# Projecting batch 1's image-token keys on the tensor engine from a second zero-padded operand instead of loading them back from DRAM

A Trainium2 kernel in raw Bass, reviewed for correctness before it was run.

## The reference

~~~python
import numpy as np
import jax
import jax.numpy as jnp
def _softmax(x, axis=-1):
    return jax.nn.softmax(x, axis=axis)
def _gelu(x):
    return jax.nn.gelu(x, approximate=True)
def _silu(x):
    return jax.nn.silu(x)
def _sigmoid(x):
    return jax.nn.sigmoid(x)
def _layernorm(x, axis=-1, eps=1e-05):
    m = jnp.mean(x, axis=axis, keepdims=True)
    v = jnp.var(x, axis=axis, keepdims=True)
    return (x - m) / jnp.sqrt(v + eps)
def _scatter_add(tgt, idx, src, axis=0):
    return tgt.at[idx].add(src)
def _segment_sum(src, seg, n):
    return jax.ops.segment_sum(src, seg, n)
kernel_name = 'mk_xattn_seq_d1_seqx_r8_3158ad'
def setup_inputs(seed: int=0):
    np.random.seed(seed)
    _w = jnp.asarray
    def _rec_inputs():
        import jax
        import jax.numpy as jnp
        _rk = jax.random.key(seed)
        x = -0.000719 + 1.001 * jax.random.normal(jax.random.fold_in(_rk, 1), (16, 128, 160), jnp.float32)
        _lenS = 128 - jax.random.randint(jax.random.fold_in(_rk, 7), (16,), 0, max(1, 128 // 4) + 1, jnp.int32)
        _lenS2 = 128 - jax.random.randint(jax.random.fold_in(_rk, 8), (16,), 0, max(1, 128 // 4) + 1, jnp.int32)
        _ctx_2048P = jax.random.normal(jax.random.fold_in(_rk, 11), (16, 16, 256), jnp.float32)
        _ctx_2048c = jax.random.dirichlet(jax.random.fold_in(_rk, 511), 0.3 * jnp.ones((16,), jnp.float32), (16, 128))
        _ctx_2048t = jnp.einsum('bsk,bkd->bsd', _ctx_2048c, _ctx_2048P)
        _ctx_2048t = _ctx_2048t * jax.lax.rsqrt(jnp.mean(jnp.square(_ctx_2048t)) + 1e-12) * 0.953939
        ctx_2048 = 0.00257118 + 0.99863 * (_ctx_2048t + 0.3 * jax.random.normal(jax.random.fold_in(_rk, 611), (16, 128, 256), jnp.float32))
        fside_S_0 = jax.random.uniform(jax.random.fold_in(_rk, 12), (128,), jnp.float32, 0.0, 0.999706)
        return (x, ctx_2048, fside_S_0)
    x, ctx_2048, fside_S_0 = _rec_inputs()
    def _L0_xattn_setup():
        import jax, jax.numpy as jnp
        import numpy as np
        HEADS = 20
        NUM_TOKENS = 4
        IP_SCALE = 1.0
        SEM_SCALE = 0.5
        RESCALE = 1.0
        EPS = 1e-12
        def _l2norm(x, axis=-1):
            n = jnp.sqrt(jnp.sum(x * x, axis=axis, keepdims=True))
            return x / jnp.maximum(n, EPS)
        key = jax.random.key(seed)
        ks = jax.random.split(key, 10)
        B, S, C = (2, 128, 160)
        T, E = (81, 256)
        inp = {'hidden_states': jax.random.normal(ks[0], (B, S, C), jnp.float32), 'encoder_hidden_states': jax.random.normal(ks[1], (B, T, E), jnp.float32), 'spatial_mask': jax.random.uniform(ks[2], (S,), jnp.float32), 'W_q': jax.random.normal(ks[3], (C, C), jnp.float32) * C ** (-0.5), 'W_k': jax.random.normal(ks[4], (E, C), jnp.float32) * E ** (-0.5), 'W_v': jax.random.normal(ks[5], (E, C), jnp.float32) * E ** (-0.5), 'W_k_ip': jax.random.normal(ks[6], (E, C), jnp.float32) * E ** (-0.5), 'W_v_ip': jax.random.normal(ks[7], (E, C), jnp.float32) * E ** (-0.5), 'W_out': jax.random.normal(ks[8], (C, C), jnp.float32) * C ** (-0.5), 'b_out': jnp.zeros((C,), jnp.float32)}
        return inp
    _L0_xattn_all = _L0_xattn_setup()
    _L0_xattn_in = {k: v for k, v in _L0_xattn_all.items() if k in ('W_q', 'W_k', 'W_v', 'W_k_ip', 'W_v_ip', 'W_out', 'b_out')}
    del _L0_xattn_all
    return {'x': x, 'ctx_2048': ctx_2048, 'fside_S_0': fside_S_0, 'L0_xattn_W_q': _L0_xattn_in['W_q'], 'L0_xattn_W_k': _L0_xattn_in['W_k'], 'L0_xattn_W_v': _L0_xattn_in['W_v'], 'L0_xattn_W_k_ip': _L0_xattn_in['W_k_ip'], 'L0_xattn_W_v_ip': _L0_xattn_in['W_v_ip'], 'L0_xattn_W_out': _L0_xattn_in['W_out'], 'L0_xattn_b_out': _L0_xattn_in['b_out']}
def reference(x, ctx_2048, fside_S_0, L0_xattn_W_q, L0_xattn_W_k, L0_xattn_W_v, L0_xattn_W_k_ip, L0_xattn_W_v_ip, L0_xattn_W_out, L0_xattn_b_out):
    import jax
    import jax.numpy as jnp
    def _L0_xattn_ref(hidden_states, encoder_hidden_states, spatial_mask, W_q, W_k, W_v, W_k_ip, W_v_ip, W_out, b_out):
        import jax, jax.numpy as jnp
        import numpy as np
        HEADS = 20
        NUM_TOKENS = 4
        IP_SCALE = 1.0
        SEM_SCALE = 0.5
        RESCALE = 1.0
        EPS = 1e-12
        def _l2norm(x, axis=-1):
            n = jnp.sqrt(jnp.sum(x * x, axis=axis, keepdims=True))
            return x / jnp.maximum(n, EPS)
        B, S, C = hidden_states.shape
        H = HEADS
        Dh = C // H
        attn_scale = Dh ** (-0.5)
        residual = hidden_states
        text_ehs = encoder_hidden_states[:, :-NUM_TOKENS]
        ip_ehs = encoder_hidden_states[:, -NUM_TOKENS:]
        def heads(x):
            return x.reshape(B, -1, H, Dh).transpose(0, 2, 1, 3)
        q = heads(hidden_states @ W_q)
        k_t = heads(text_ehs @ W_k)
        v_t = heads(text_ehs @ W_v)
        scores_t = jnp.einsum('bhsd,bhtd->bhst', q, k_t) * attn_scale
        probs_t = jax.nn.softmax(scores_t, axis=-1)
        text_out = jnp.einsum('bhst,bhtd->bhsd', probs_t, v_t)
        text_out = text_out.transpose(0, 2, 1, 3).reshape(B, S, C)
        k_ip = heads(ip_ehs @ W_k_ip)
        v_ip = heads(ip_ehs @ W_v_ip)
        attn_scores = jnp.einsum('bhsd,bhnd->bhsn', q, k_ip) * attn_scale
        qsem = jnp.einsum('bhst,bte->bhse', probs_t, text_ehs)
        qsem = _l2norm(qsem)
        ip_n = _l2norm(ip_ehs)
        sem = jnp.einsum('bhse,bne->bhsn', qsem, ip_n)
        sem = jax.lax.stop_gradient(sem)
        fused = attn_scores + SEM_SCALE * sem
        probs_ip = jax.nn.softmax(fused, axis=-1)
        probs_ip = probs_ip * spatial_mask[None, None, :, None]
        ip_out = jnp.einsum('bhsn,bhnd->bhsd', probs_ip, v_ip)
        ip_out = ip_out.transpose(0, 2, 1, 3).reshape(B, S, C)
        out = text_out + IP_SCALE * ip_out
        out = out @ W_out + b_out
        out = out + residual
        return out / RESCALE
    x = _L0_xattn_ref(x, ctx_2048, fside_S_0, L0_xattn_W_q, L0_xattn_W_k, L0_xattn_W_v, L0_xattn_W_k_ip, L0_xattn_W_v_ip, L0_xattn_W_out, L0_xattn_b_out)
    return x
_drawn_inputs = setup_inputs
def setup_inputs(seed=0):
    import zlib
    import numpy as np
    out = dict(_drawn_inputs(seed))
    spreads = {'L0_xattn_b_out': (0.0, 0.1)}
    factors = {}
    for name, (base, spread) in spreads.items():
        noise = np.random.default_rng([zlib.crc32(name.encode()), seed]).standard_normal(out[name].shape)
        drawn = base * np.exp(spread * noise) if base else spread * noise
        out[name] = jnp.asarray(drawn.astype(out[name].dtype))
    for name, factor in factors.items():
        out[name] = (out[name] * factor).astype(out[name].dtype)
    return out
~~~

## The kernel before

This version passed the check below.

Parts that the change does not touch are left out, as marked.

~~~python
from contextlib import ExitStack
import concourse.bass as bass
from concourse import mybir
F32 = mybir.dt.float32
F32R = mybir.dt.float32r
ALU = mybir.AluOpType
ACT = mybir.ActivationFunctionType
AX_X = mybir.AxisListType.X
B, S, C = 16, 128, 160
H, D = 20, 8
T, NIP, E = 124, 4, 256
TOK = T + NIP
EC = E // 128
CH = C // 2
CR = CH + 1
HG = 4
G = H // HG
PG = HG // 2
NPAIR = H // 2
PARTED = (0, 3, 4, 5)
TAIL = 3
LAST = B - TAIL
SCALE = float(D) ** -0.5
EPS2 = 1e-24
MAIN = D + 1 + NIP + T
SMALL = 2 * (D + 1 + NIP)
RW = SMALL + T
BANK = 512
def xattn_program(nc, xT, xn, ctxT, ipT, ipn, smask, wq, wkv, wkvip, wout, ident, hmask, kip_d, vip_d, out):
    with ExitStack() as ctx:
        def sb(name, shape, dt=F32):
            return ctx.enter_context(nc.sbuf_tensor(name, shape, dt))
        def sem(name):
            return ctx.enter_context(nc.semaphore(name))
# ... lines 35 to 37 left out
        wq_scaled = sb("wq_scaled", [CH, 2, C])
        wkv_sb = sb("wkv_sb", [128, EC, 2 * C])
        wkvip_sb = sb("wkvip_sb", [128, EC, 2 * C])
        wout_sb = sb("wout_sb", [CR, 2, C])
        ident_sb = sb("ident_sb", [128, 128])
# ... lines 43 to 49 left out
        tail_rden = sb("tail_rden", [S, H])
        tail_guard = sb("tail_guard", [S, H])
        tail_clamped = sb("tail_clamped", [S, H])
        tail_rnorm = sb("tail_rnorm", [S, H])
        tail_text = sb("tail_text", [S, C])
        tail_fused = sb("tail_fused", [S, H, NIP])
        tail_centred = two(sb, "tail_centred", [S, H, NIP])
        tail_exp = two(sb, "tail_exp", [S, H, NIP])
        tail_max = sb("tail_max", [S, H])
        tail_sum = sb("tail_sum", [S, H])
        tail_rip = sb("tail_rip", [S, H])
        tail_probs = two(sb, "tail_probs", [S, H, NIP])
        tail_xn = sb("tail_xn", [S, C])
        tail_out = sb("tail_out", [S, C])
        warm = sb("warm", [128, 128])
        zip_sb = sb("zip_sb", [128, EC, TOK])
        ipT_sb = sb("ipT_sb", [128, EC, B * NIP])
        ip_sb = sb("ip_sb", [B * NIP, E])
        ip_junk = sb("ip_junk", [B * NIP, E])
        ip_ss = sb("ip_ss", [B * NIP, 3])
        ipunit = sb("ipunit", [B * NIP, E])
        ipunitT = sb("ipunitT", [128, EC, B * NIP])
        kip_split = sb("kip_split", [B * NIP, H, 2, 2, D])
        vip_sb = sb("vip_sb", [B * NIP, C])
        xT_sb = two(sb, "xT_sb", [CH, 2, S])
        xn_sb = two(sb, "xn_sb", [S, C])
        ctxT_sb = two(sb, "ctxT_sb", [128, EC, TOK])
        g_stage = sb("g_stage", [TOK, NIP + TOK])
        v_stage = sb("v_stage", [T, C])
        k_split = sb("k_split", [TOK, H, 2, 2, D], F32R)
        q_split = sb("q_split", [S, H, 2, 2, D], F32R)
# ... lines 81 to 115 left out
        def bank(name):
            return ctx.enter_context(nc.psum_tensor(name, [128, BANK], F32))
        score_ps = two(bank, "score_ps")
        probsT_ps = two(bank, "probsT_ps")
        main_ps = two(bank, "main_ps")
        pa = bank("pa")
        pb = bank("pb")
        s_ipn_in = sem("s_ipn_in")
# ... lines 124 to 127 left out
        s_const_in = sem("s_const_in")
        s_kip_out = sem("s_kip_out")
        s_vip_out = sem("s_vip_out")
        s_ctx_in = two(sem, "s_ctx_in")
        s_xT_in = two(sem, "s_xT_in")
        s_xn_in = two(sem, "s_xn_in")
        s_vrep_in = two(sem, "s_vrep_in")
        s_kip_in = sem("s_kip_in")
        s_grep = two(sem, "s_grep")
        s_kd03 = two(sem, "s_kd03")
# ... lines 138 to 150 left out
        s_tail_mm = sem("s_tail_mm")
        s_tail_stats = sem("s_tail_stats")
        s_tail_rnorm = sem("s_tail_rnorm")
        s_tail_text = sem("s_tail_text")
        s_tail_chain = sem("s_tail_chain")
        s_tail_centred = sem("s_tail_centred")
        s_tail_exp = sem("s_tail_exp")
        s_tail_probs = sem("s_tail_probs")
        s_warm = sem("s_warm")
        s_zip = sem("s_zip")
        s_zip_in = sem("s_zip_in")
        s_wk_in = sem("s_wk_in")
        s_wkip_in = sem("s_wkip_in")
        s_wvip_in = sem("s_wvip_in")
        s_k0_mm = sem("s_k0_mm")
        s_v0 = sem("s_v0")
        s_ident_r = sem("s_ident_r")
        s_fill = sem("s_fill")
        s_zeros = two(sem, "s_zeros")
        s_ipnorm = sem("s_ipnorm")
        s_iprn = sem("s_iprn")
        s_ipunit = sem("s_ipunit")
        s_ipunit_T = sem("s_ipunit_T")
        s_ipunitT = sem("s_ipunitT")
        s_ipk_mm = sem("s_ipk_mm")
        s_kip = sem("s_kip")
        s_ipv_mm = sem("s_ipv_mm")
        s_vip = sem("s_vip")
        s_wq = sem("s_wq")
        s_ctx_mm = sem("s_ctx_mm")
        s_q_mm = sem("s_q_mm")
        s_kT = sem("s_kT")
# ... lines 183 to 188 left out
        s_final_mm = sem("s_final_mm")
        s_gstage = sem("s_gstage")
        s_khi = sem("s_khi")
        s_qhi = sem("s_qhi")
# ... lines 193 to 207 left out
        s_final = sem("s_final")
        s_ipcol = sem("s_ipcol")
        s_vcopy = sem("s_vcopy")
        s_rnorm = sem("s_rnorm")
# ... lines 212 to 222 left out
        def windows(eng, window):
# ... lines 224 to 228 left out
            for w in range(B - 2, B):
                window(w, w % 2, w // 2, w)
        def has(w, lag=0, ahead=0):
            return w is None or 0 <= w - lag + ahead < B
        def has_group(w, g, lag):
            return w is None or 0 <= G * w + g - lag < G * B
        def wait(eng, s, value):
            if isinstance(value, int) and value <= 0:
                return
            eng.wait_ge(s, value)
# ... lines 239 to 241 left out
            wait(eng, s_ipprobs, 2 * (b - 2))
            wait(eng, s_ipout, 3 * (b - 3))
            eng.tensor_tensor(ip_prod[:, :, :, :], vrep[n][:, :, :, :],
                               ip_probs[:, :, :].rearrange("s h m -> s m h").unsqueeze(3).broadcast_to([S, NIP, H, D]),
                               ALU.mult).then_inc(s_ipout, 1)
            r = ip_prod[:, :, :, :].rearrange("s m h d -> s m (h d)")
            wait(eng, s_ipout, 3 * (b - 3) + 1)
            eng.tensor_tensor(ip_half[:, :, :], r[:, 0:2, :], r[:, 2:4, :], ALU.add).then_inc(s_ipout, 1)
            wait(eng, s_ipout, 3 * (b - 3) + 2)
            wait(eng, s_attn, b - 3)
            eng.tensor_tensor(ip_out[:, :], ip_half[:, 0, :], ip_half[:, 1, :], ALU.add).then_inc(s_ipout, 1)
        @block.sync
        def _(sp):
            sp.dma_start(ctxT_sb[0][:, :, 0:T], ctxT[0]).then_inc(s_ctx_in[0], 16)
            sp.wait_ge(s_zip, 1)
            sp.dma_start(zip_sb[:, :, T:TOK], ipT[:, :, 0:NIP]).then_inc(s_zip_in, 16)
            sp.dma_start(xT_sb[0][:, :, :], xT[0]).then_inc(s_xT_in[0], 16)
            sp.dma_start(ident_sb[:, :], ident).then_inc(s_ident_in, 16)
            sp.dma_start(ip_sb[:, :], ipn).then_inc(s_ipn_in, 16)
            sp.dma_start(wkv_sb[:, :, 0:C], wkv[:, :, 0:C]).then_inc(s_wv_in, 16)
            sp.dma_start(ipT_sb[:, :, :], ipT).then_inc(s_ipT_in, 16)
            sp.dma_start(wkvip_sb[:, :, C:2 * C], wkvip[:, :, C:2 * C]).then_inc(s_wvip_in, 16)
            sp.dma_start(ctxT_sb[1][:, :, 0:T], ctxT[1]).then_inc(s_ctx_in[1], 16)
            sp.dma_start(xT_sb[1][:, :, :], xT[1]).then_inc(s_xT_in[1], 16)
            sp.wait_ge(s_gstage, 1)
            sp.dma_start(main_rhs[0][:, :, D + 1:D + 1 + NIP + TOK],
                         g_stage[:, :].unsqueeze(1).broadcast_to([TOK, NPAIR, NIP + TOK])).then_inc(s_grep[0], 16)
            sp.wait_ge(s_kip, 2)
            sp.dma_start(kip_d, kip_split[:, :, :, :, :].rearrange("t h c a d -> t (h c a d)")).then_inc(s_kip_out, 16)
            sp.wait_ge(s_vip, 1)
            sp.dma_start(vip_d, vip_sb[:, :]).then_inc(s_vip_out, 16)
            sp.dma_start(smask_sb[:, :], smask).then_inc(s_const_in, 16)
            sp.dma_start(wout_sb[:, :, :], wout).then_inc(s_const_in, 16)
            sp.dma_start(hmask_sb[:, :, :], hmask).then_inc(s_hmask_in, 16)
            sp.wait_ge(s_kip_out, 16)
            sp.wait_ge(s_zeros[1], 1)
            def window(b, p, i, w):
                n = 1 - p
                if has(w) and has(w, ahead=1):
                    wait(sp, s_kT, b + 1)
                    wait(sp, s_kq4, b + 1)
                    sp.dma_start(k_split[T:TOK, :, :, :, :].rearrange("t h c a d -> t (h c a d)").bitcast(F32),
                                 kip_d[bass.ds((b + 1) * NIP, NIP), :]).then_inc(s_kip_in, 16)
                if has(w) and has(w, ahead=2):
                    wait(sp, s_ctx_mm, b + 1)
                    sp.dma_start(ctxT_sb[p][:, :, 0:T], ctxT[b + 2]).then_inc(s_ctx_in[p], 16)
                    wait(sp, s_q_mm, b + 1)
                    sp.dma_start(xT_sb[p][:, :, :], xT[b + 2]).then_inc(s_xT_in[p], 16)
                if has(w, lag=2):
                    wait(sp, s_final, b - 3)
                    sp.dma_start(xn_sb[p][:, :], xn[b - 2]).then_inc(s_xn_in[p], 16)
                    if w == 2:
                        sp.wait_ge(s_vip_out, 16)
                    if w is None or w - 2 < LAST:
                        wait(sp, s_ipout, 3 * (b - 4) + 1)
                        sp.dma_start(vrep[p][:, :, :, :].rearrange("s m h d -> s (m h d)"),
                                     bass.AP(vip_d.tensor, vip_d.offset + (b - 2) * (NIP * C),
                                             [[0, S], [1, NIP * C]])).then_inc(s_vrep_in[p], 16)
                if has(w, ahead=1):
                    wait(sp, s_scores, G * b)
                    wait(sp, s_kst03, b + 2)
# ... lines 303 to 305 left out
                    wait(sp, s_main, NPAIR * b)
                    wait(sp, s_gstage, b + 2)
                    sp.dma_start(main_rhs[n][:, :, D + 1:D + 1 + NIP + TOK],
                                 g_stage[:, :].unsqueeze(1).broadcast_to([TOK, NPAIR, NIP + TOK])).then_inc(s_grep[n], 16)
# ... lines 310 to 316 left out
            windows(sp, window)
            sp.dma_start(tail_xn[:, :], xn[B - 1]).then_inc(s_tail_xn_in, 16)
            sp.wait_ge(s_final, LAST)
            sp.dma_start(xn_sb[0][:, :], xn[B - 2]).then_inc(s_xn_in[0], 16)
            sp.wait_ge(s_final, LAST + 1)
            sp.dma_start(out[LAST], out_sb[1][:, :]).then_inc(s_store[1], 16)
            sp.wait_ge(s_final, LAST + 2)
            sp.dma_start(out[LAST + 1], out_sb[0][:, :]).then_inc(s_store[0], 16)
            sp.wait_ge(s_final, LAST + 3)
            sp.dma_start(out[LAST + 2], tail_out[:, :]).then_inc(s_tail_store, 16)
            sp.wait_ge(s_store[0], 16 * (B // 2))
            sp.wait_ge(s_store[1], 16 * (B // 2 - 1))
            sp.wait_ge(s_tail_store, 16)
        @block.gpsimd
        def _(pool):
            pool.memset(zip_sb[:, :, :], 0.0).then_inc(s_zip, 1)
            pool.memset(ctxT_sb[0][:, :, T:TOK], 0.0).then_inc(s_zip, 1)
            pool.memset(one[:, :], 1.0)
            pool.memset(exponent[:, :], -0.5).then_inc(s_fill, 1)
            for n in range(2):
                pool.memset(bass.AP(main_rhs[n], D, [[NPAIR * RW, TOK], [RW, NPAIR], [RW - 2 * D - 1, 2]]), 1.0)
            pool.memset(oT[:, :, :], 1.0).then_inc(s_fill, 1)
            pool.wait_ge(s_ipnorm, 2)
            pool.wait_ge(s_fill, 2)
            pool.tensor_tensor(ip_ss[:, 2:3], ip_ss[:, 1:2], exponent[0:B * NIP, 0:1], ALU.pow).then_inc(s_iprn, 1)
            def v_columns(n):
                r = main_rhs[n]
                vs = v_stage[:, :].rearrange("t (r a d) -> t r a d", a=2, d=D)
                ones = one[0:T, 0:1].unsqueeze(2).broadcast_to([T, NPAIR, D])
                pool.tensor_tensor(r[0:T, :, 0:D], vs[:, :, 0, :], ones, ALU.mult)
                pool.tensor_tensor(r[0:T, :, RW - D:RW], vs[:, :, 1, :], ones, ALU.mult).then_inc(s_vcopy, 1)
            pool.wait_ge(s_ipunitT, 1)
            pool.wait_ge(s_k0_mm, 1)
            for b in range(2):
                pool.tensor_copy(ctxT_sb[b][:, :, T:TOK], ipunitT[:, :, b * NIP:(b + 1) * NIP]).then_inc(s_ipcol, 1)
            pool.wait_ge(s_v0, 1)
            v_columns(0)
            pool.memset(k_diag[1][:, :, :, :].bitcast(F32), 0.0).then_inc(s_zeros[1], 1)
            def per_head(t, width):
                return t[:, :].rearrange("s (r a) -> s r a", a=2).unsqueeze(3).broadcast_to([S, NPAIR, 2, width])
            def window(b, p, i, w):
                n = 1 - p
                num = bass.AP(small[p], 0, [[NPAIR * SMALL, S], [SMALL, NPAIR], [SMALL - NIP, 2], [1, NIP]])
                v_sum = bass.AP(small[p], NIP + 1, [[NPAIR * SMALL, S], [SMALL, NPAIR], [D, 2], [1, D]])
                if has(w, lag=2):
                    wait(pool, s_rnorm, b - 1)
                    pool.tensor_tensor(fused[:, :, :].rearrange("s (r a) m -> s r a m", a=2), num,
                                       per_head(rnorm, NIP), ALU.mult).then_inc(s_fuse, 1)
                    wait(pool, s_fuse, 2 * (b - 2) + 1)
                    wait(pool, s_ipstage, b - 1)
                    pool.tensor_tensor(fused[:, :, :], fused[:, :, :], ip_stage[:, :, :], ALU.add).then_inc(s_fuse, 1)
                if has(w, lag=3):
                    ip_output(pool, b, p, i)
                if has(w, lag=2):
# ... lines 371 to 373 left out
                if has(w, lag=1):
                    wait(pool, s_max, G * b)
                    wait(pool, s_fuse, 2 * (b - 1))
                    pool.tensor_tensor(ip_stage[:, :, :], ip_score[n][:, :, :],
                                       one[:, 0:1].unsqueeze(2).broadcast_to([S, H, NIP]), ALU.mult).then_inc(s_ipstage, 1)
                if has(w) and has(w, ahead=2):
                    wait(pool, s_ctx_mm, b + 1)
                    pool.tensor_copy(ctxT_sb[p][:, :, T:TOK],
                                     ipunitT[:, :, bass.ds((b + 2) * NIP, NIP)]).then_inc(s_ipcol, 1)
                if has(w, lag=2):
                    wait(pool, s_ipmax, b - 1)
                    pool.tensor_tensor(centred[:, :, :], fused[:, :, :],
                                       ipmax[:, :].unsqueeze(2).broadcast_to([S, H, NIP]), ALU.subtract).then_inc(s_centred, 1)
                if has(w, lag=2):
# ... lines 388 to 390 left out
                    pool.tensor_tensor(ipsum[:, :], ip_exp_half[:, :, 0], ip_exp_half[:, :, 1], ALU.add).then_inc(s_ipsum, 1)
                if has(w, ahead=1):
                    wait(pool, s_khi, b + 2)
                    wait(pool, s_main, NPAIR * b)
# ... lines 395 to 432 left out
        def _(act):
            act.dma_start(wkv_sb[:, :, C:2 * C], wkv[:, :, C:2 * C]).then_inc(s_wk_in, 16)
            act.dma_start(wkvip_sb[:, :, 0:C], wkvip[:, :, 0:C]).then_inc(s_wkip_in, 16)
            act.dma_start(wq_sb[:, :, :], wq).then_inc(s_wq_in, 16)
            act.wait_ge(s_wq_in, 16)
            act.activation(wq_scaled[:, :, :], wq_sb[:, :, :], ACT.Copy, scale=SCALE).then_inc(s_wq, 1)
            act.wait_ge(s_k0_mm, 1)
            act.activation(k_split[:, :, :, 0, :], doubled(probsT_ps[0][:, 0:C]), ACT.Copy).then_inc(s_khi, 1)
            act.wait_ge(s_q_mm, 1)
            act.activation(q_split[:, :, 0, :, :], doubled(probsT_ps[1][:, 0:C]), ACT.Copy).then_inc(s_qhi, 1)
            act.wait_ge(s_kT, 1)
            act.wait_ge(s_zeros[0], 1)
            for j in range(2):
                rows = slice(32 * j, 32 * j + 32)
                last = act.activation(k_diag[0][rows, 0:G - 1, j, :], pa[rows, :].rearrange("r (g t) -> r g t", t=TOK), ACT.Copy)
                if j == 0:
                    last.then_inc(s_kd03[0], 32)
# ... lines 450 to 458 left out
            act.wait_ge(s_qlo, 1)
            act.activation(v_stage[:, :], probsT_ps[1][0:T, C:2 * C], ACT.Copy).then_inc(s_v0, 1)
            act.wait_ge(s_ctx_mm, 1)
            act.activation(g_stage[:, NIP:NIP + TOK], pa[:, 0:TOK], ACT.Copy)
            act.activation(g_stage[:, 0:NIP], pa[:, T:TOK], ACT.Copy).then_inc(s_gstage, 1)
            def transposed(t, tp):
                wait(act, s_transp, t + 1)
# ... lines 466 to 468 left out
            def window(b, p, i, w):
                n = 1 - p
                for g in range(G):
                    grp = b * G + g
                    if g == 0 and has(w, ahead=1):
                        wait(act, s_ctx_mm, b + 2)
                        wait(act, s_grep[p], 16 * (i + 1))
                        act.activation(g_stage[:, NIP:NIP + TOK], pa[:, 0:TOK], ACT.Copy)
                        act.activation(g_stage[:, 0:NIP], pa[:, T:TOK], ACT.Copy).then_inc(s_gstage, 1)
                        wait(act, s_vcopy, b + 1)
                        act.activation(v_stage[:, :], pa[0:T, TOK:TOK + C], ACT.Copy)
# ... lines 480 to 536 left out
        def _(dve):
# ... lines 538 to 556 left out
            for j in range(2, HG):
                rows = slice(32 * j, 32 * j + 32)
                dve.tensor_copy(k_diag[0][rows, 0:G - 1, j, :],
                                pa[rows, :].rearrange("r (g t) -> r g t", t=TOK)).then_inc(s_kd03[0], 16)
            dve.wait_ge(s_kq4, 1)
            for j in range(2, HG):
# ... lines 563 to 565 left out
            dve.tensor_copy(ipunitT[:, :, :].rearrange("p c t -> p (c t)"),
                            score_ps[1][:, 0:EC * B * NIP]).then_inc(s_ipunitT, 1)
            dve.wait_ge(s_kd4[0], 64)
            dve.tensor_copy(q_stack[0][:, G - 1, :], pb[:, TOK:TOK + S]).then_inc(s_st4, 1)
# ... lines 570 to 596 left out
            def window(b, p, i, w):
                n = 1 - p
                for g in range(G):
# ... lines 600 to 618 left out
                    if g == 4 and has(w, lag=3):
# ... lines 620 to 622 left out
                        dve.tensor_tensor(out_sb[n][:, :], pb[:, 0:C], xn_sb[n][:, :], ALU.add).then_inc(s_final, 1)
                    if g == 2 and w == 0:
                        dve.wait_ge(s_vipT_mm, 1)
                        kips = doubled(main_ps[0][0:B * NIP, 0:C])
# ... lines 627 to 633 left out
                    if has_group(w, g, 4):
                        norms(b, p, g)
                    if g == 1 and has(w, lag=2):
                        wait(dve, s_fuse, 2 * (b - 1))
                        dve.tensor_reduce(ipmax[:, :], fused[:, :, :], AX_X, ALU.max).then_inc(s_ipmax, 1)
                    if g == 3 and has(w, lag=3):
                        wait(dve, s_oT_tr, b - 2)
                        wait(dve, s_final_mm, b - 3)
                        dve.tensor_copy(oT[0:CH, :, :].rearrange("c a s -> c (a s)"), pb[0:CH, 0:2 * S]).then_inc(s_oT, 1)
                    if has(w):
# ... lines 644 to 648 left out
                        dve.tensor_reduce(negmax[p][:, HG * g:HG * g + HG], sc[:, :, 0:T], AX_X, ALU.max,
                                          negate=True).then_inc(s_max, 1)
                    if g == 0 and has(w, ahead=1):
                        wait(dve, s_khi, b + 2)
                        dve.tensor_tensor(k_split[0:T, :, :, 1, :], doubled(pa[0:T, TOK + C:TOK + 2 * C]),
                                          k_split[0:T, :, :, 0, :], ALU.subtract).then_inc(s_klo, 1)
            windows(dve, window)
# ... lines 656 to 705 left out
            dve.wait_ge(s_store[1], 16 * (B // 2 - 2))
            dve.tensor_tensor(out_sb[1][:, :], pa[:, 0:C], xn_sb[1][:, :], ALU.add).then_inc(s_final, 1)
            over_image_tokens(1)
            dve.wait_ge(s_tail_mm, 2)
            dve.wait_ge(s_xn_in[0], 16 * (B // 2))
            dve.wait_ge(s_store[0], 16 * (B // 2 - 1))
            dve.tensor_tensor(out_sb[0][:, :], probsT_ps[0][:, 0:C], xn_sb[0][:, :], ALU.add).then_inc(s_final, 1)
            dve.wait_ge(s_tail_mm, 3)
            dve.wait_ge(s_tail_xn_in, 16)
            dve.tensor_tensor(tail_out[:, :], probsT_ps[1][:, 0:C], tail_xn[:, :], ALU.add).then_inc(s_final, 1)
        @block.tensor
        def _(pe):
            def stacked(split, g):
                return split[:, HG * g:HG * g + HG, :, :, :].rearrange("t h a b d -> t (h a b d)")
            def project(dst, n, rhs, first, last):
                for c in range(EC):
                    mm = pe.matmul(dst, n[:, c, :], rhs(c), start=(first and c == 0), stop=(last and c == EC - 1))
                return mm
            pe.wait_ge(s_warm, 1)
            for k in range(10):
                pe.matmul(main_ps[1][:, 0:128], warm[:, :], warm[:, :], start=True, stop=True)
            pe.wait_ge(s_ctx_in[0], 16)
            pe.wait_ge(s_zip, 2)
            pe.wait_ge(s_wk_in, 16)
            project(probsT_ps[0][:, 0:C], ctxT_sb[0], lambda c: wkv_sb[:, c, C:2 * C], True, False)
            pe.wait_ge(s_zip_in, 16)
            pe.wait_ge(s_wkip_in, 16)
            project(probsT_ps[0][:, 0:C], zip_sb, lambda c: wkvip_sb[:, c, 0:C], False, True).then_inc(s_k0_mm, 1)
            pe.wait_ge(s_xT_in[0], 16)
            pe.wait_ge(s_wq, 1)
            project(probsT_ps[1][:, 0:C], xT_sb[0], lambda c: wq_scaled[:, c, :], True, True)
            pe.wait_ge(s_wv_in, 16)
            project(probsT_ps[1][:, C:2 * C], ctxT_sb[0], lambda c: wkv_sb[:, c, 0:C], True, True).then_inc(s_q_mm, 1)
            pe.wait_ge(s_klo, 1)
            pe.wait_ge(s_ident_r, 1)
            for k in range(G - 1):
                mm = pe.matmul(pa[:, k * TOK:(k + 1) * TOK], stacked(k_split, k), ident_r_sb[:, :], start=True, stop=True)
            mm.then_inc(s_kT, 1)
            pe.matmul(pb[:, 0:TOK], stacked(k_split, G - 1), ident_r_sb[:, :], start=True, stop=True)
            pe.wait_ge(s_qlo, 1)
            pe.matmul(pb[:, TOK:TOK + S], stacked(q_split, G - 1), ident_r_sb[:, :], start=True, stop=True).then_inc(s_kq4, 1)
            for k in range(G - 1):
                mm = pe.matmul(main_ps[1][:, k * S:(k + 1) * S], stacked(q_split, k), ident_r_sb[:, :], start=True, stop=True)
            mm.then_inc(s_qT, 1)
            pe.wait_ge(s_ident_in, 16)
            pe.wait_ge(s_ipunit, 1)
            for c in range(EC):
                mm = pe.transpose(score_ps[1][:, c * B * NIP:(c + 1) * B * NIP], ipunit[:, c * 128:(c + 1) * 128],
                                  ident_sb[0:B * NIP, 0:B * NIP])
# ... lines 755 to 757 left out
            for x in range(2):
                project(main_ps[0][0:B * NIP, x * C:(x + 1) * C], ipT_sb, lambda c: wkvip_sb[:, c, x * C:(x + 1) * C], True, True)
            for x in range(2):
                for c in range(EC):
                    mm = pe.matmul(main_ps[0][0:CH, 2 * C + x * TAIL * NIP:2 * C + (x + 1) * TAIL * NIP],
                                   wkvip_sb[:, c, C + x * CH:C + (x + 1) * CH], ipT_sb[:, c, LAST * NIP:B * NIP],
                                   start=(c == 0), stop=(c == EC - 1))
            mm.then_inc(s_vipT_mm, 1)
            pe.wait_ge(s_ipcol, 1)
            pe.wait_ge(s_kst03, 1)
            pe.wait_ge(s_kd03[0], 64)
            project(pa[:, 0:TOK], ctxT_sb[0], lambda c: ctxT_sb[0][:, c, :], True, True).then_inc(s_ctx_mm, 1)
            def project_gkv(b, p, i, w):
                n = 1 - p
                wait(pe, s_ctx_in[n], 16 * (i + p + 1))
                wait(pe, s_ipcol, b + 2)
                if w == 0:
                    pe.wait_ge(s_gstage, 1)
                wait(pe, s_qst03, b + 1)
                for lo, width, rhs in ((0, TOK, None), (TOK, C, 0), (TOK + C, C, C)):
                    for c in range(EC):
                        r = ctxT_sb[n][:, c, :] if rhs is None else wkv_sb[:, c, rhs:rhs + C]
                        mm = pe.matmul(pa[:, lo:lo + width], ctxT_sb[n][:, c, :], r, start=(c == 0), stop=(c == EC - 1))
                mm.then_inc(s_ctx_mm, 1)
            def transposes(b, p, g):
                tg, tb = (g - 2) % G, (p if g >= 2 else 1 - p)
                tp = (p * G + g) % 2
                wait(pe, s_exp, b * G + g - 1)
                wait(pe, s_probsT, b * G + g - 3)
                for j in range(HG):
                    mm = pe.transpose(probsT_ps[tp][0:T, j * S:(j + 1) * S], probs[tb][:, HG * tg + j, :],
                                      ident_sb[:, :])
                mm.then_inc(s_transp, 1)
            def mains(b, p, i, g, w):
# ... lines 792 to 799 left out
                for r in range(PG):
# ... lines 801 to 803 left out
                    pe.matmul(main_ps[r][:, 0:MAIN], probsT[mp][:, 2 * r, :], blk[:, RW - MAIN:RW],
                              start=True, stop=True)
                    pe.matmul(main_ps[r][:, MAIN:2 * MAIN], probsT[mp][:, 2 * r + 1, :], blk[:, 0:MAIN],
                              start=True, stop=True).then_inc(s_main, 1)
            def window(b, p, i, w):
                n = 1 - p
                for g in range(G):
                    grp = b * G + g
                    if g == 0 and has(w, ahead=1) and w != 0:
                        project_gkv(b, p, i, w)
                    if g == 3 and has(w, lag=3):
                        wait(pe, s_attn, b - 2)
                        if has(w, ahead=1):
                            wait(pe, s_qlo, b + 2)
                        wait(pe, s_final, b - 3)
# ... lines 819 to 821 left out
                    if has(w):
                        if w == 0 and g == 0:
                            pe.wait_ge(s_kst03, 1)
                            pe.wait_ge(s_ipunitT, 1)
                        if w == 0 and g == 2:
                            pe.wait_ge(s_v0, 1)
                        if g == 0:
                            wait(pe, s_kd03[p], 64 * (i + 1))
                            wait(pe, s_qst03, b + 1)
                        if g == G - 1:
                            wait(pe, s_kd4[p], 64 * (i + 1))
                        wait(pe, s_exp, grp - 1)
                        pe.matmul(score_ps[(p * G + g) % 2][:, :], q_stack[p][:, g, :],
                                  k_diag[p][:, g, :, :].rearrange("r h t -> r (h t)"), start=True,
                                  stop=True).then_inc(s_scores, 1)
                    if g == 0 and w == 0:
                        project_gkv(b, p, i, w)
                    if g == 4 and has(w, ahead=1):
                        wait(pe, s_final, b - 2)
                        wait(pe, s_qlo, b + 2)
                        pe.matmul(pb[:, 0:TOK], stacked(k_split, G - 1), ident_r_sb[:, :], start=True, stop=True)
                        pe.matmul(pb[:, TOK:TOK + S], stacked(q_split, G - 1), ident_r_sb[:, :], start=True,
                                  stop=True).then_inc(s_kq4, 1)
                    if has_group(w, g, 2):
                        transposes(b, p, g)
                    if g == 3 and has(w, lag=3):
                        if w == 3:
                            pe.wait_ge(s_const_in, 16 * 2)
                        wait(pe, s_oT, b - 2)
                        for c in range(2):
                            mm = pe.matmul(pb[:, 0:C], oT[:, c, :], wout_sb[:, c, :], start=(c == 0), stop=(c == 1))
                        mm.then_inc(s_final_mm, 1)
                    if has_group(w, g, 3):
                        mains(b, p, i, g, w)
                    if g == 0 and has(w, ahead=1):
                        if w == 0:
                            pe.wait_ge(s_kd4[0], 64)
                        wait(pe, s_xT_in[n], 16 * (i + p + 1))
                        wait(pe, s_final, b - 3)
                        wait(pe, s_st4, b + 1)
                        for c in range(2):
                            mm = pe.matmul(pb[:, 0:C], xT_sb[n][:, c, :], wq_scaled[:, c, :], start=(c == 0), stop=(c == 1))
                        mm.then_inc(s_q_mm, 1)
                    if g == 1 and has(w, ahead=1):
                        wait(pe, s_klo, b + 2)
                        wait(pe, s_kip_in, 16 * (b + 1))
                        for k in range(G - 1):
                            mm = pe.matmul(pa[:, k * TOK:(k + 1) * TOK], stacked(k_split, k), ident_r_sb[:, :],
                                           start=True, stop=True)
                        mm.then_inc(s_kT, 1)
                    if g == 2 and has(w, ahead=1):
                        wait(pe, s_qlo, b + 2)
                        wait(pe, s_kst03, b + 2)
                        for k in range(G - 1):
                            mm = pe.matmul(pa[:, k * S:(k + 1) * S], stacked(q_split, k), ident_r_sb[:, :],
                                           start=True, stop=True)
                        mm.then_inc(s_qT, 1)
            windows(pe, window)
            def turn_text(src, bank):
                for x in range(2):
                    mm = pe.transpose(bank[0:CH, x * S:(x + 1) * S], src[:, x * CH:(x + 1) * CH], ident_sb[:, :])
# ... lines 883 to 885 left out
            def project_text(k, bank):
                for x in range(2):
                    pe.matmul(bank[:, 0:C], tailT[k][:, x, :], wout_sb[:, x, :], start=(x == 0), stop=False)
            def project_probs(k, bank):
                return pe.matmul(bank[:, 0:C], tailT[k][0:H * NIP, 2, :], vw_sb[:, k, :], start=False, stop=True)
            transposes(B, 0, 0)
            pe.wait_ge(s_text, LAST + 1)
            pe.wait_ge(s_ipprobs, 2 * (LAST + 1))
            pe.wait_ge(s_final, LAST)
            turn_text(text[1], pa)
            turn_probs(ip_probs, pa).then_inc(s_tail_tr, 1)
            mains(B, 0, B // 2, 0, B)
            transposes(B, 0, 1)
# ... lines 899 to 910 left out
            pe.wait_ge(s_tail_T, 1)
            project_text(0, pa)
            pe.wait_ge(s_vw, 1)
            project_probs(0, pa).then_inc(s_tail_mm, 1)
            pe.wait_ge(s_tail_T, 2)
            pe.wait_ge(s_tail_probs, 1)
            turn_probs(tail_probs[0], score_ps[0]).then_inc(s_tail_tr, 1)
            pe.wait_ge(s_probsT, B * G)
            project_text(1, probsT_ps[0])
            pe.wait_ge(s_tail_T, 3)
            project_text(2, probsT_ps[1])
            pe.wait_ge(s_tail_T, 4)
            project_probs(1, probsT_ps[0]).then_inc(s_tail_mm, 1)
            pe.wait_ge(s_tail_probs, 2)
            turn_probs(tail_probs[1], score_ps[1]).then_inc(s_tail_tr, 1)
            pe.wait_ge(s_tail_T, 5)
            project_probs(2, probsT_ps[1]).then_inc(s_tail_mm, 1)
def kernel(x, ctx_2048, fside_S_0, L0_xattn_W_q, L0_xattn_W_k, L0_xattn_W_v, L0_xattn_W_k_ip, L0_xattn_W_v_ip,
           L0_xattn_W_out, L0_xattn_b_out):
# ... lines 930 to 943 left out
    arrays = {
        "xT": np.ascontiguousarray(x.reshape(B, S, 2, CH).transpose(0, 3, 2, 1)),
        "xn": np.ascontiguousarray(x),
        "ctxT": np.ascontiguousarray(cx[:, :T].reshape(B, T, EC, 128).transpose(0, 3, 2, 1)),
        "ipT": np.ascontiguousarray(ip.reshape(B * NIP, EC, 128).transpose(2, 1, 0)),
        "ipn": ip,
        "smask": np.ascontiguousarray(np.asarray(fside_S_0).reshape(S, 1)),
        "wq": chunks(np.asarray(L0_xattn_W_q), 2),
        "wkv": chunks(np.concatenate([wv_swapped, wk], 1), EC),
        "wkvip": chunks(np.concatenate([wkip, wvip], 1), EC),
        "wout": wout_rows,
        "ident": np.eye(128, dtype=np.float32),
        "hmask": np.ascontiguousarray(np.repeat(np.eye(H, dtype=np.float32), D, axis=0).reshape(2, CH, H).transpose(1, 0, 2)),
    }
    nc = bacc.Bacc("TRN2", target_bir_lowering=False, num_devices=1)
    args = {name: nc.dram_tensor(name, a.shape, mybir.dt.from_np(a.dtype), kind="ExternalInput").ap()
            for name, a in arrays.items()}
    kip_d = nc.dram_tensor("kip_d", (B * NIP, 4 * C), F32, kind="Internal").ap()
    vip_d = nc.dram_tensor("vip_d", (B * NIP, C), F32, kind="Internal").ap()
    out = nc.dram_tensor("out", (B, S, C), F32, kind="ExternalOutput").ap()
# ... lines 964 to 967 left out
~~~

## The change

The first steady-state window had to wait for batch 1's image-token keys to travel through `kip_d` in DRAM. The change treats batch 1 as the preamble already treats batch 0: a second `zip_sb` slot holds zeros plus that batch's four image-token columns. Projecting this slot with `wkvip_sb` accumulates the image keys into rows T:TOK of the same PSUM region as the text keys. The load from `kip_d` then starts with batch 2, and the `s_kip_in` counts drop by one transfer.

~~~diff
--- before.py
+++ after.py
@@ -61,9 +61,9 @@
         tail_probs = two(sb, "tail_probs", [S, H, NIP])
         tail_xn = sb("tail_xn", [S, C])
         tail_out = sb("tail_out", [S, C])
         warm = sb("warm", [128, 128])
-        zip_sb = sb("zip_sb", [128, EC, TOK])
+        zip_sb = two(sb, "zip_sb", [128, EC, TOK])
         ipT_sb = sb("ipT_sb", [128, EC, B * NIP])
         ip_sb = sb("ip_sb", [B * NIP, E])
         ip_junk = sb("ip_junk", [B * NIP, E])
         ip_ss = sb("ip_ss", [B * NIP, 3])
@@ -162,8 +162,9 @@
         s_wk_in = sem("s_wk_in")
         s_wkip_in = sem("s_wkip_in")
         s_wvip_in = sem("s_wvip_in")
         s_k0_mm = sem("s_k0_mm")
+        s_k1_mm = sem("s_k1_mm")
         s_v0 = sem("s_v0")
         s_ident_r = sem("s_ident_r")
         s_fill = sem("s_fill")
         s_zeros = two(sem, "s_zeros")
@@ -253,16 +254,18 @@
         @block.sync
         def _(sp):
             sp.dma_start(ctxT_sb[0][:, :, 0:T], ctxT[0]).then_inc(s_ctx_in[0], 16)
             sp.wait_ge(s_zip, 1)
-            sp.dma_start(zip_sb[:, :, T:TOK], ipT[:, :, 0:NIP]).then_inc(s_zip_in, 16)
+            sp.dma_start(zip_sb[0][:, :, T:TOK], ipT[:, :, 0:NIP]).then_inc(s_zip_in, 16)
             sp.dma_start(xT_sb[0][:, :, :], xT[0]).then_inc(s_xT_in[0], 16)
             sp.dma_start(ident_sb[:, :], ident).then_inc(s_ident_in, 16)
             sp.dma_start(ip_sb[:, :], ipn).then_inc(s_ipn_in, 16)
             sp.dma_start(wkv_sb[:, :, 0:C], wkv[:, :, 0:C]).then_inc(s_wv_in, 16)
             sp.dma_start(ipT_sb[:, :, :], ipT).then_inc(s_ipT_in, 16)
             sp.dma_start(wkvip_sb[:, :, C:2 * C], wkvip[:, :, C:2 * C]).then_inc(s_wvip_in, 16)
             sp.dma_start(ctxT_sb[1][:, :, 0:T], ctxT[1]).then_inc(s_ctx_in[1], 16)
+            sp.wait_ge(s_zip, 3)
+            sp.dma_start(zip_sb[1][:, :, T:TOK], ipT[:, :, NIP:2 * NIP]).then_inc(s_zip_in, 16)
             sp.dma_start(xT_sb[1][:, :, :], xT[1]).then_inc(s_xT_in[1], 16)
             sp.wait_ge(s_gstage, 1)
             sp.dma_start(main_rhs[0][:, :, D + 1:D + 1 + NIP + TOK],
                          g_stage[:, :].unsqueeze(1).broadcast_to([TOK, NPAIR, NIP + TOK])).then_inc(s_grep[0], 16)
@@ -272,13 +275,14 @@
             sp.dma_start(vip_d, vip_sb[:, :]).then_inc(s_vip_out, 16)
             sp.dma_start(smask_sb[:, :], smask).then_inc(s_const_in, 16)
             sp.dma_start(wout_sb[:, :, :], wout).then_inc(s_const_in, 16)
             sp.dma_start(hmask_sb[:, :, :], hmask).then_inc(s_hmask_in, 16)
-            sp.wait_ge(s_kip_out, 16)
             sp.wait_ge(s_zeros[1], 1)
             def window(b, p, i, w):
                 n = 1 - p
-                if has(w) and has(w, ahead=1):
+                if has(w) and has(w, ahead=1) and w != 0:
+                    if w == 1:
+                        sp.wait_ge(s_kip_out, 16)
                     wait(sp, s_kT, b + 1)
                     wait(sp, s_kq4, b + 1)
                     sp.dma_start(k_split[T:TOK, :, :, :, :].rearrange("t h c a d -> t (h c a d)").bitcast(F32),
                                  kip_d[bass.ds((b + 1) * NIP, NIP), :]).then_inc(s_kip_in, 16)
@@ -328,10 +332,12 @@
             sp.wait_ge(s_store[1], 16 * (B // 2 - 1))
             sp.wait_ge(s_tail_store, 16)
         @block.gpsimd
         def _(pool):
-            pool.memset(zip_sb[:, :, :], 0.0).then_inc(s_zip, 1)
+            pool.memset(zip_sb[0][:, :, :], 0.0).then_inc(s_zip, 1)
             pool.memset(ctxT_sb[0][:, :, T:TOK], 0.0).then_inc(s_zip, 1)
+            pool.memset(zip_sb[1][:, :, :], 0.0).then_inc(s_zip, 1)
+            pool.memset(ctxT_sb[1][:, :, T:TOK], 0.0).then_inc(s_zip, 1)
             pool.memset(one[:, :], 1.0)
             pool.memset(exponent[:, :], -0.5).then_inc(s_fill, 1)
             for n in range(2):
                 pool.memset(bass.AP(main_rhs[n], D, [[NPAIR * RW, TOK], [RW, NPAIR], [RW - 2 * D - 1, 2]]), 1.0)
@@ -346,13 +352,14 @@
                 pool.tensor_tensor(r[0:T, :, 0:D], vs[:, :, 0, :], ones, ALU.mult)
                 pool.tensor_tensor(r[0:T, :, RW - D:RW], vs[:, :, 1, :], ones, ALU.mult).then_inc(s_vcopy, 1)
             pool.wait_ge(s_ipunitT, 1)
             pool.wait_ge(s_k0_mm, 1)
-            for b in range(2):
-                pool.tensor_copy(ctxT_sb[b][:, :, T:TOK], ipunitT[:, :, b * NIP:(b + 1) * NIP]).then_inc(s_ipcol, 1)
+            pool.tensor_copy(ctxT_sb[0][:, :, T:TOK], ipunitT[:, :, 0:NIP]).then_inc(s_ipcol, 1)
             pool.wait_ge(s_v0, 1)
             v_columns(0)
             pool.memset(k_diag[1][:, :, :, :].bitcast(F32), 0.0).then_inc(s_zeros[1], 1)
+            pool.wait_ge(s_k1_mm, 1)
+            pool.tensor_copy(ctxT_sb[1][:, :, T:TOK], ipunitT[:, :, NIP:2 * NIP]).then_inc(s_ipcol, 1)
             def per_head(t, width):
                 return t[:, :].rearrange("s (r a) -> s r a", a=2).unsqueeze(3).broadcast_to([S, NPAIR, 2, width])
             def window(b, p, i, w):
                 n = 1 - p
@@ -729,9 +736,9 @@
             pe.wait_ge(s_wk_in, 16)
             project(probsT_ps[0][:, 0:C], ctxT_sb[0], lambda c: wkv_sb[:, c, C:2 * C], True, False)
             pe.wait_ge(s_zip_in, 16)
             pe.wait_ge(s_wkip_in, 16)
-            project(probsT_ps[0][:, 0:C], zip_sb, lambda c: wkvip_sb[:, c, 0:C], False, True).then_inc(s_k0_mm, 1)
+            project(probsT_ps[0][:, 0:C], zip_sb[0], lambda c: wkvip_sb[:, c, 0:C], False, True).then_inc(s_k0_mm, 1)
             pe.wait_ge(s_xT_in[0], 16)
             pe.wait_ge(s_wq, 1)
             project(probsT_ps[1][:, 0:C], xT_sb[0], lambda c: wq_scaled[:, c, :], True, True)
             pe.wait_ge(s_wv_in, 16)
@@ -770,10 +777,8 @@
             def project_gkv(b, p, i, w):
                 n = 1 - p
                 wait(pe, s_ctx_in[n], 16 * (i + p + 1))
                 wait(pe, s_ipcol, b + 2)
-                if w == 0:
-                    pe.wait_ge(s_gstage, 1)
                 wait(pe, s_qst03, b + 1)
                 for lo, width, rhs in ((0, TOK, None), (TOK, C, 0), (TOK + C, C, C)):
                     for c in range(EC):
                         r = ctxT_sb[n][:, c, :] if rhs is None else wkv_sb[:, c, rhs:rhs + C]
@@ -834,9 +839,17 @@
                         pe.matmul(score_ps[(p * G + g) % 2][:, :], q_stack[p][:, g, :],
                                   k_diag[p][:, g, :, :].rearrange("r h t -> r (h t)"), start=True,
                                   stop=True).then_inc(s_scores, 1)
                     if g == 0 and w == 0:
-                        project_gkv(b, p, i, w)
+                        pe.wait_ge(s_ctx_in[1], 16)
+                        pe.wait_ge(s_gstage, 1)
+                        pe.wait_ge(s_zip, 4)
+                        project(pa[:, TOK + C:TOK + 2 * C], ctxT_sb[1], lambda c: wkv_sb[:, c, C:2 * C], True, False)
+                        pe.wait_ge(s_zip_in, 32)
+                        project(pa[:, TOK + C:TOK + 2 * C], zip_sb[1], lambda c: wkvip_sb[:, c, 0:C], False, True)
+                        project(pa[:, TOK:TOK + C], ctxT_sb[1], lambda c: wkv_sb[:, c, 0:C], True, True).then_inc(s_k1_mm, 1)
+                        pe.wait_ge(s_ipcol, 2)
+                        project(pa[:, 0:TOK], ctxT_sb[1], lambda c: ctxT_sb[1][:, c, :], True, True).then_inc(s_ctx_mm, 1)
                     if g == 4 and has(w, ahead=1):
                         wait(pe, s_final, b - 2)
                         wait(pe, s_qlo, b + 2)
                         pe.matmul(pb[:, 0:TOK], stacked(k_split, G - 1), ident_r_sb[:, :], start=True, stop=True)
@@ -863,9 +876,9 @@
                             mm = pe.matmul(pb[:, 0:C], xT_sb[n][:, c, :], wq_scaled[:, c, :], start=(c == 0), stop=(c == 1))
                         mm.then_inc(s_q_mm, 1)
                     if g == 1 and has(w, ahead=1):
                         wait(pe, s_klo, b + 2)
-                        wait(pe, s_kip_in, 16 * (b + 1))
+                        wait(pe, s_kip_in, 16 * b)
                         for k in range(G - 1):
                             mm = pe.matmul(pa[:, k * TOK:(k + 1) * TOK], stacked(k_split, k), ident_r_sb[:, :],
                                            start=True, stop=True)
                         mm.then_inc(s_kT, 1)
~~~

## The check

The check is the build for the chip, then a run in the instruction-level simulator with its race detector on. The run must end, and the outputs must be finite and agree with the reference within bounds. The ways it can end:

A. it passes
B. a data race: two accesses to the same memory (SBUF, PSUM or DRAM) that nothing orders, a PSUM bank conflict among them
C. a semaphore race: a wait that different increments can meet, or an increment or clear that is not ordered with a wait and can change what the wait sees
D. deadlock or hang: instructions wait on each other for ever, whether the build finds the cycle, the simulator stops, or the run times out
E. NaN or inf turns up in an output or on the way
F. wrong values: finite, but they differ from the reference by more than the check allows
G. a read of memory that was never written or still holds another tile's data, or an access out of bounds
H. the build refuses the kernel: no space, an operand or instruction that the hardware rules do not allow, or a check of the builder such as low-precision accumulation
I. the chip stops the program with an error

## The review, before the run

**Least trusted place: `s_zip_in`.** It used to count one transfer. Now SP issues two on it: `zip_sb[0][:, :, T:TOK]` and, after `sp.wait_ge(s_zip, 3)`, `zip_sb[1][:, :, T:TOK]`.

PE still does `pe.wait_ge(s_zip_in, 16)` before reading `zip_sb[0]`, and later waits for 32. The second issue is gated only by Pool's third memset, which depends on nothing PE does. SP does not wait for the first transfer either. Both can therefore be in flight when PE tests for 16.

The Trainium skill ("DMA: Bandwidth & Descriptors") says a transfer's 16 comes from up to 16 engines finishing independently, and transfers from one issuer do not complete in FIFO order. Eight increments from each transfer would satisfy the wait while `zip_sb[0]` is incomplete. The wait for 32 is sound because it is the total.

The other visible DMA semaphores avoid this. `s_ctx_in` and `s_xT_in` are split by slot, each load of `wq`, `wkv` and `wkvip` has its own, and the visible wait on the shared `s_const_in` is for the total. `s_zip` also has intermediate waits (1, 2, 3, 4), but one engine increments it in order.

**Second fault: nothing consumes the new keys.** The product lands in `pa[T:TOK, TOK + C:TOK + 2 * C]`. The DVE window still writes `k_split[0:T, :, :, 1, :]` from `pa[0:T, ...]`.

The ACT high-half copy is not shown. It must also stop at T: in the old version a full-height copy would have clashed with the unordered DMA into `k_split[T:TOK]`.

With `w != 0` on that DMA, no instruction writes rows T:TOK for batch 1. `wait(pe, s_kip_in, 16 * b)` is zero at b=0, so PE transposes batch 0's image keys. These are finite and initialised, so no NaN arises. Batch 1's image softmax would use another batch's keys, an error far above rounding. It would surface only in the output comparison, after a race report.

**Checked and found safe**
- `ctxT_sb[1][:, :, T:TOK]`: the memset is ordered to PE by `s_zip` 4. Pool's overwrite waits for `s_k1_mm`, and the Gram matmul waits for `s_ipcol` 2.
- `s_k1_mm` sits on the last V matmul, after the K matmuls in PE order, so both reads of the zero columns are complete.
- `zip_sb[1]`: the memset is `s_zip` 3, SP waits for 3 before the load, and PE waits for `s_zip` 4 and `s_zip_in` 32.
- `pa`: the waits for `s_kst03` 1 and for `s_kd03[0]` at 64 cover the old key-transpose readers and `s_gstage` 1 covers batch 0's Gram readers. ACT reads again only at `s_ctx_mm` 2.
- PSUM accumulation: the K group opens with start on its first matmul and continues through the `zip_sb[1]` matmuls with no other group between. V and Gram use disjoint columns. The last column is 448 of 512.
- Dropping the `s_qst03` wait is harmless, because the g=0 score matmul has just waited for the same value.
- `s_kip_in`: windows 1 to 14 give 14 transfers, and PE's largest wait is 16·14. The window 1 load waits for `s_kT` 2, `s_kq4` 2 and `s_kip_out`.
- Deadlock: PE's `s_ipcol` 2 needs Pool past `s_v0`, the `k_diag[1]` memset and `s_k1_mm`, all reachable. SP issues the second load before its `s_gstage` and `s_kip` waits, so there is no cycle.
- `s_ipcol` values: batch 0 gives 1, batch 1 gives 2, and window 0 gives 3 for the next `project_gkv`.
- Space: `zip_sb` grows by 1 KiB per partition, plus one semaphore.

The open question is whether the detector treats two transfers on one issuing queue as ordered. If it does, the run ends with wrong values for batch 1.

Chances: A 2%, B 3%, C 52%, D 2%, E 1%, F 38%, G 1%, H 1%, I 0%.

Forecast: C.

## The result

The version failed with a semaphore race.

~~~text
SemaphoreRace: SP (I-63) increments semaphore 146:s_zip_in from 16 to 32 and is not ordered after PE (I-2252)'s wait for it >= 16, which can be met by SP (I-54) (incremented it to 16) and also by this update: on hardware the wait may pass after either.
~~~

## The repair

A later version passed the same check. Against the failing version:

~~~diff
--- before.py
+++ after.py
@@ -152,19 +152,19 @@
         s_tail_stats = sem("s_tail_stats")
         s_tail_rnorm = sem("s_tail_rnorm")
         s_tail_text = sem("s_tail_text")
         s_tail_chain = sem("s_tail_chain")
         s_tail_centred = sem("s_tail_centred")
         s_tail_exp = sem("s_tail_exp")
         s_tail_probs = sem("s_tail_probs")
         s_warm = sem("s_warm")
         s_zip = sem("s_zip")
-        s_zip_in = sem("s_zip_in")
+        s_zip_in = two(sem, "s_zip_in")
         s_wk_in = sem("s_wk_in")
         s_wkip_in = sem("s_wkip_in")
         s_wvip_in = sem("s_wvip_in")
         s_k0_mm = sem("s_k0_mm")
         s_k1_mm = sem("s_k1_mm")
         s_v0 = sem("s_v0")
         s_ident_r = sem("s_ident_r")
         s_fill = sem("s_fill")
         s_zeros = two(sem, "s_zeros")
@@ -249,28 +249,28 @@
             wait(eng, s_ipout, 3 * (b - 3) + 1)
             eng.tensor_tensor(ip_half[:, :, :], r[:, 0:2, :], r[:, 2:4, :], ALU.add).then_inc(s_ipout, 1)
             wait(eng, s_ipout, 3 * (b - 3) + 2)
             wait(eng, s_attn, b - 3)
             eng.tensor_tensor(ip_out[:, :], ip_half[:, 0, :], ip_half[:, 1, :], ALU.add).then_inc(s_ipout, 1)
         @block.sync
         def _(sp):
             sp.dma_start(ctxT_sb[0][:, :, 0:T], ctxT[0]).then_inc(s_ctx_in[0], 16)
             sp.wait_ge(s_zip, 1)
-            sp.dma_start(zip_sb[0][:, :, T:TOK], ipT[:, :, 0:NIP]).then_inc(s_zip_in, 16)
+            sp.dma_start(zip_sb[0][:, :, T:TOK], ipT[:, :, 0:NIP]).then_inc(s_zip_in[0], 16)
             sp.dma_start(xT_sb[0][:, :, :], xT[0]).then_inc(s_xT_in[0], 16)
             sp.dma_start(ident_sb[:, :], ident).then_inc(s_ident_in, 16)
             sp.dma_start(ip_sb[:, :], ipn).then_inc(s_ipn_in, 16)
             sp.dma_start(wkv_sb[:, :, 0:C], wkv[:, :, 0:C]).then_inc(s_wv_in, 16)
             sp.dma_start(ipT_sb[:, :, :], ipT).then_inc(s_ipT_in, 16)
             sp.dma_start(wkvip_sb[:, :, C:2 * C], wkvip[:, :, C:2 * C]).then_inc(s_wvip_in, 16)
             sp.dma_start(ctxT_sb[1][:, :, 0:T], ctxT[1]).then_inc(s_ctx_in[1], 16)
             sp.wait_ge(s_zip, 3)
-            sp.dma_start(zip_sb[1][:, :, T:TOK], ipT[:, :, NIP:2 * NIP]).then_inc(s_zip_in, 16)
+            sp.dma_start(zip_sb[1][:, :, T:TOK], ipT[:, :, NIP:2 * NIP]).then_inc(s_zip_in[1], 16)
             sp.dma_start(xT_sb[1][:, :, :], xT[1]).then_inc(s_xT_in[1], 16)
             sp.wait_ge(s_gstage, 1)
             sp.dma_start(main_rhs[0][:, :, D + 1:D + 1 + NIP + TOK],
                          g_stage[:, :].unsqueeze(1).broadcast_to([TOK, NPAIR, NIP + TOK])).then_inc(s_grep[0], 16)
             sp.wait_ge(s_kip, 2)
             sp.dma_start(kip_d, kip_split[:, :, :, :, :].rearrange("t h c a d -> t (h c a d)")).then_inc(s_kip_out, 16)
             sp.wait_ge(s_vip, 1)
             sp.dma_start(vip_d, vip_sb[:, :]).then_inc(s_vip_out, 16)
             sp.dma_start(smask_sb[:, :], smask).then_inc(s_const_in, 16)
@@ -478,19 +478,20 @@
                 for g in range(G):
                     grp = b * G + g
                     if g == 0 and has(w, ahead=1):
                         wait(act, s_ctx_mm, b + 2)
                         wait(act, s_grep[p], 16 * (i + 1))
                         act.activation(g_stage[:, NIP:NIP + TOK], pa[:, 0:TOK], ACT.Copy)
                         act.activation(g_stage[:, 0:NIP], pa[:, T:TOK], ACT.Copy).then_inc(s_gstage, 1)
                         wait(act, s_vcopy, b + 1)
                         act.activation(v_stage[:, :], pa[0:T, TOK:TOK + C], ACT.Copy)
-                        act.activation(k_split[0:T, :, :, 0, :], doubled(pa[0:T, TOK + C:TOK + 2 * C]),
+                        kr = TOK if w == 0 else T
+                        act.activation(k_split[0:kr, :, :, 0, :], doubled(pa[0:kr, TOK + C:TOK + 2 * C]),
                                        ACT.Copy).then_inc(s_khi, 1)
                     if g == 3 and has(w) and has(w, ahead=1):
                         wait(act, s_qT, b + 2)
                         act.activation(q_stack[n][:, 0:G - 1, :].rearrange("r g t -> r (g t)"), pa[:, :],
                                        ACT.Copy).then_inc(s_qst03, 1)
                     if g == 4 and has(w) and has(w, ahead=1):
                         wait(act, s_kq4, b + 2)
                         act.activation(k_stack[:, G - 1, :], pb[:, 0:TOK], ACT.Copy)
                         act.activation(q_stack[n][:, G - 1, :], pb[:, TOK:TOK + S], ACT.Copy).then_inc(s_st4, 1)
@@ -651,20 +652,21 @@
                         wait(dve, s_scores, grp + 1)
                         if g == 0:
                             wait(dve, s_ipstage, b - 1)
                         sc = score_ps[(p * G + g) % 2][:, :].rearrange("s (h t) -> s h t", t=TOK)
                         dve.tensor_copy(ip_score[p][:, HG * g:HG * g + HG, :], sc[:, :, T:TOK])
                         dve.tensor_reduce(negmax[p][:, HG * g:HG * g + HG], sc[:, :, 0:T], AX_X, ALU.max,
                                           negate=True).then_inc(s_max, 1)
                     if g == 0 and has(w, ahead=1):
                         wait(dve, s_khi, b + 2)
-                        dve.tensor_tensor(k_split[0:T, :, :, 1, :], doubled(pa[0:T, TOK + C:TOK + 2 * C]),
-                                          k_split[0:T, :, :, 0, :], ALU.subtract).then_inc(s_klo, 1)
+                        kr = TOK if w == 0 else T
+                        dve.tensor_tensor(k_split[0:kr, :, :, 1, :], doubled(pa[0:kr, TOK + C:TOK + 2 * C]),
+                                          k_split[0:kr, :, :, 0, :], ALU.subtract).then_inc(s_klo, 1)
             windows(dve, window)
             tiles = (tail_guard, tail_rden, tail_clamped)
             def text_out(n, dst, denom):
                 v_sum = bass.AP(small[n], NIP + 1, [[NPAIR * SMALL, S], [SMALL, NPAIR], [D, 2], [1, D]])
                 per = denom[:, :].rearrange("s (r a) -> s r a", a=2).unsqueeze(3).broadcast_to([S, NPAIR, 2, D])
                 dve.tensor_tensor(dst[:, :].rearrange("s (r a d) -> s r a d", a=2, d=D), v_sum, per,
                                   ALU.mult).then_inc(s_tail_text, 1)
             def over_image_tokens(k):
                 dve.wait_ge(s_tail_exp, k + 1)
@@ -729,19 +731,19 @@
                     mm = pe.matmul(dst, n[:, c, :], rhs(c), start=(first and c == 0), stop=(last and c == EC - 1))
                 return mm
             pe.wait_ge(s_warm, 1)
             for k in range(10):
                 pe.matmul(main_ps[1][:, 0:128], warm[:, :], warm[:, :], start=True, stop=True)
             pe.wait_ge(s_ctx_in[0], 16)
             pe.wait_ge(s_zip, 2)
             pe.wait_ge(s_wk_in, 16)
             project(probsT_ps[0][:, 0:C], ctxT_sb[0], lambda c: wkv_sb[:, c, C:2 * C], True, False)
-            pe.wait_ge(s_zip_in, 16)
+            pe.wait_ge(s_zip_in[0], 16)
             pe.wait_ge(s_wkip_in, 16)
             project(probsT_ps[0][:, 0:C], zip_sb[0], lambda c: wkvip_sb[:, c, 0:C], False, True).then_inc(s_k0_mm, 1)
             pe.wait_ge(s_xT_in[0], 16)
             pe.wait_ge(s_wq, 1)
             project(probsT_ps[1][:, 0:C], xT_sb[0], lambda c: wq_scaled[:, c, :], True, True)
             pe.wait_ge(s_wv_in, 16)
             project(probsT_ps[1][:, C:2 * C], ctxT_sb[0], lambda c: wkv_sb[:, c, 0:C], True, True).then_inc(s_q_mm, 1)
             pe.wait_ge(s_klo, 1)
             pe.wait_ge(s_ident_r, 1)
@@ -838,19 +840,19 @@
                         wait(pe, s_exp, grp - 1)
                         pe.matmul(score_ps[(p * G + g) % 2][:, :], q_stack[p][:, g, :],
                                   k_diag[p][:, g, :, :].rearrange("r h t -> r (h t)"), start=True,
                                   stop=True).then_inc(s_scores, 1)
                     if g == 0 and w == 0:
                         pe.wait_ge(s_ctx_in[1], 16)
                         pe.wait_ge(s_gstage, 1)
                         pe.wait_ge(s_zip, 4)
                         project(pa[:, TOK + C:TOK + 2 * C], ctxT_sb[1], lambda c: wkv_sb[:, c, C:2 * C], True, False)
-                        pe.wait_ge(s_zip_in, 32)
+                        pe.wait_ge(s_zip_in[1], 16)
                         project(pa[:, TOK + C:TOK + 2 * C], zip_sb[1], lambda c: wkvip_sb[:, c, 0:C], False, True)
                         project(pa[:, TOK:TOK + C], ctxT_sb[1], lambda c: wkv_sb[:, c, 0:C], True, True).then_inc(s_k1_mm, 1)
                         pe.wait_ge(s_ipcol, 2)
                         project(pa[:, 0:TOK], ctxT_sb[1], lambda c: ctxT_sb[1][:, c, :], True, True).then_inc(s_ctx_mm, 1)
                     if g == 4 and has(w, ahead=1):
                         wait(pe, s_final, b - 2)
                         wait(pe, s_qlo, b + 2)
                         pe.matmul(pb[:, 0:TOK], stacked(k_split, G - 1), ident_r_sb[:, :], start=True, stop=True)
                         pe.matmul(pb[:, TOK:TOK + S], stacked(q_split, G - 1), ident_r_sb[:, :], start=True,
~~~

## Which parts matter

Each of these was run through the same check:

- only the part of the repair at lines 487 to 487 (from `act.activation(k_split[0:T, :, :, 0, :], doubled(pa[0:T, TOK + C:TOK +`) of the failing version: failed with a semaphore race, as before
- only the part of the repair at lines 660 to 661 (from `dve.tensor_tensor(k_split[0:T, :, :, 1, :], doubled(pa[0:T, TOK + C:TO`) of the failing version: failed with a semaphore race, as before
- the repair without its part at lines 487 to 487 (from `act.activation(k_split[0:T, :, :, 0, :], doubled(pa[0:T, TOK + C:TOK +`) of the failing version: passed the check
- the repair without its part at lines 660 to 661 (from `dve.tensor_tensor(k_split[0:T, :, :, 1, :], doubled(pa[0:T, TOK + C:TO`) of the failing version: passed the check

## Why

**The fault.** The change makes two transfers count on one semaphore:

- `sp.dma_start(zip_sb[0][:, :, T:TOK], ipT[:, :, 0:NIP]).then_inc(s_zip_in, 16)`
- `sp.dma_start(zip_sb[1][:, :, T:TOK], ipT[:, :, NIP:2 * NIP]).then_inc(s_zip_in, 16)`

PE still holds the old wait, `pe.wait_ge(s_zip_in, 16)`, in front of the matmuls that read `zip_sb[0]`. In the earlier version one transfer stood behind that wait, so 16 meant that it had landed.

**How the message comes about.** Between the two issues SP waits only at `sp.wait_ge(s_zip, 3)`, which Pool's third memset satisfies. Nothing in that chain depends on PE having passed its wait or on the first transfer having finished. The second increment, from 16 to 32, is therefore not ordered after PE's wait for 16, and either transfer's counts can help to meet it. The tool says this: "the wait may pass after either". The wait for 32 has no such fault, because 32 is the total of both.

**What cures it.** `s_zip_in = two(sem, "s_zip_in")` gives each slot its own semaphore. The issues count on `s_zip_in[0]` and `s_zip_in[1]`, and each PE wait asks for 16 on its own slot. Each 16 is again the whole of one transfer, so this removes the ambiguity and does not merely silence the report. The two row edits, each applied alone, still gave a semaphore race, and neither line mentions `s_zip_in`.

**The row edits** (`kr = TOK if w == 0 else T`, on ACT and on DVE) have nothing to do with the race. They address a second gap in the change: `w != 0` removed the load of batch 1's image-key rows, and in window 0 both halves of `k_split` were written only for rows `0:T`. The new product for rows `T:TOK` was never used.

Leaving out either edit while keeping the rest passed. A likely reason lies in the split form. With only the DVE edit, the low half becomes the new key minus the old high half, so high plus low still gives about batch 1's key. With only the ACT edit, the high half is right and the low half keeps batch 0's residue, which the check evidently tolerates.

**Not settled.** Splitting the semaphore without either row edit was not run. By reading, batch 1 would then use batch 0's image keys, but no run shows whether the bounds catch it. Both row edits together without the split were not run either.

## On a chip

The fault can do harm on a chip: the Trainium skill, "DMA: Bandwidth & Descriptors", says that with two transfers in flight on one semaphore, early engine completions of the second can fill the count before the first has fully landed. By the code, PE would then multiply columns of `zip_sb[0]` that still hold the memset's zeros, giving finite but wrong image keys for batch 0. Seven other loads are issued between the two, so it would probably be rare, but no wait excludes it.

## The review in hindsight

The forecast was right. The deciding step was asking what holds back the second issue: "The second issue is gated only by Pool's third memset, which depends on nothing PE does". From there it separated the wait for 16, a partial count, from the wait for 32, a total.

It also inferred, from the old unordered load into `k_split[T:TOK]`, that the ACT copy not shown must stop at T. The repair's removed line, `k_split[0:T, :, :, 0, :]`, confirms that. The wrong values it expected from this gap were not reached in the failing run, and no run isolates them.

The review treated rows `T:TOK` as unwritten by both engines, which was correct for the failing version. That writing just one half would be enough to pass came out only from the runs of parts.

## What to carry to other kernels

When a change adds a second transfer to a semaphore that used to count one, look again at every old wait on it. For each wait for less than the total, check what keeps the later transfer from being issued until the earlier one has landed or that wait has passed; where nothing does, hold the later transfer back so, or give each transfer in flight its own semaphore. When a load is replaced by a computed result, also check that some instruction reads the new rows, because a race report can stop the run before the values are compared.
